# A change to a kernel

A Trainium2 kernel in raw Bass. Each change is traced through the code before it is run; then its result is given, and at the end why.

## The inputs

The reference program's inputs, by name, type and shape:

~~~text
L0_attn_x: float32 [8, 256, 128]
L0_attn_Wq: float32 [128, 128]
L0_attn_bq: float32 [128]
L0_attn_Wkd: float32 [128, 64]
L0_attn_bkd: float32 [64]
L0_attn_Wku: float32 [32, 256]
L0_attn_bku: float32 [256]
L0_attn_Wo: float32 [128, 128]
L0_attn_bo: float32 [128]
L0_ffn_shared_w1: float32 [512, 128]
L0_ffn_shared_b1: float32 [512]
L0_ffn_shared_w2: float32 [128, 512]
L0_ffn_shared_b2: float32 [128]
L0_ffn_router_w: float32 [8, 128]
L0_ffn_router_b: float32 [8]
L0_ffn_spec_w1: float32 [8, 512, 128]
L0_ffn_spec_b1: float32 [8, 512]
L0_ffn_spec_w2: float32 [8, 128, 512]
L0_ffn_spec_b2: float32 [8, 128]
L0_c: float32 [8, 128]
L0_wmod: float32 [128, 768]
L1_attn_alpha: float32 [1, 1, 128]
L1_attn_fc_w: float32 [128, 128]
L1_attn_fc_b: float32 [128]
L1_attn_fc_r_w: float32 [128, 128]
L1_attn_fc_r_b: float32 [128]
L1_attn_fc_i_w: float32 [128, 128]
L1_attn_fc_i_b: float32 [128]
L1_attn_fc_gate_w: float32 [128, 128]
L1_attn_fc_gate_b: float32 [128]
L1_attn_norm_w: float32 [128]
L1_attn_norm2_w: float32 [128]
L1_attn_mlp_gate_w: float32 [384, 128]
L1_attn_mlp_gate_b: float32 [384]
L1_attn_mlp_fc_w: float32 [384, 128]
L1_attn_mlp_fc_b: float32 [384]
L1_attn_out_w: float32 [128, 384]
L1_attn_out_b: float32 [128]
L1_ffn_Wg: float32 [128, 8]
L1_ffn_W1: float32 [8, 128, 256]
L1_ffn_W3: float32 [8, 128, 256]
L1_ffn_W2: float32 [8, 256, 128]
L1_c: float32 [8, 128]
L1_wmod: float32 [128, 768]
~~~

## The kernel

This version passes the check below. Parts that the changes do not touch are left out, as marked.

~~~python
import concourse.bass as bass
from concourse import mybir
from contextlib import ExitStack
TOK, D, BATCHES, SEQ = 2048, 128, 8, 256
BLK, NBLK = 512, 4
HEADS, HD, GROUPS = 16, 8, 4
UNITS = BATCHES * GROUPS
E0, F0 = 9, 512
E1, F1 = 8, 256
SCALE = HD ** -0.5
MASKED = -1e30
VECS = dict(bo=1, bq=4, bk=4, q_sign=1, q_keep=1, k_sign=1, k_keep=1, b1=4 * E0, pb=4, gb=3, fb=3,
            outb=1, alpha=1, norm=1, norm2=1, bkd=1, c=16, prio=8)
MATS = dict(wkd=64, wq=512, wo=512, router=8, wg=8, l1=4 * 128 + 3 * 384)
def columns(widths):
    at, out = 0, {}
    for name, width in widths.items():
        out[name] = at
        at += width
    return out, at
VAT, VN = columns(VECS)
MAT_AT, MN = columns(MATS)
def build(nc, xT, wmod, vecs, mats, kmats, rows, b2, w0, w1, comb0, comb1, outT):
    f32, r32, bf16 = mybir.dt.float32, mybir.dt.float32r, mybir.dt.bfloat16
    ALU, ACT, AX = mybir.AluOpType, mybir.ActivationFunctionType, mybir.AxisListType
    ctx = ExitStack()
    with ctx:
        def sb(name, shape, dt=f32):
            return ctx.enter_context(nc.sbuf_tensor(name, shape, dt))
        def sem(name):
            return ctx.enter_context(nc.semaphore(name))
        def f(ap):
            return ap.bitcast(f32)
        def blk(tile, t, n=BLK):
            return tile[:, t * n:(t + 1) * n]
        X = sb("X", [128, TOK])
        HN = sb("HN", [128, TOK])
        HH = sb("HH", [128, TOK], r32)
        HL = sb("HL", [128, TOK], r32)
        XC = sb("XC", [128, TOK])
        STAT = sb("STAT", [128, TOK])
        AR = sb("AR", [128, 17408])
        RA = sb("RA", [128, 8192], r32)
        WS = sb("WS", [128, 1024])
        WH = sb("WH", [128, 2, 1024], r32)
        WL = sb("WL", [128, 2, 1024], r32)
        V = sb("V", [128, VN])
        M = sb("M", [128, MN])
        LH = sb("LH", [128, MATS["l1"]], r32)
        LL = sb("LL", [128, MATS["l1"]], r32)
        KM = sb("KM", [64, 640])
        ROWS = sb("ROWS", [128, 136])
        B2 = sb("B2", [E0, 128])
        MOD = sb("MOD", [128, 2, 6, 8])
        MC = sb("MC", [128, 2, 2, 8])
        GS = sb("GS", [128, 2, 2, 8])
        GA = sb("GA", [128, 2, 2, 8])
        MG = sb("MG", [128, 2, 2, 8])
        BI = sb("BI", [128, 2, 4])
        SC = sb("SC", [128, 16])
        CON = sb("CON", [128, 4])
        OND = sb("OND", [128, 128])
        IDF = sb("IDF", [128, 128])
        IDB = sb("IDB", [128, 128], bf16)
        MKQ = sb("MKQ", [128, 128], bf16)
        MKK = sb("MKK", [128, 128], bf16)
        SP = sb("SP", [128, 4])
        PS = ctx.enter_context(nc.psum_tensor("PS", [128, 8, 512], f32))
        def vec(name, i=0):
            return V[:, VAT[name] + i:VAT[name] + i + 1]
        def mat(name, i=0, n=128):
            return M[:, MAT_AT[name] + i * n:MAT_AT[name] + (i + 1) * n]
        WMOD = AR[:, 0:1536]
        ON = AR[:, 0:8192].rearrange("p (g n) -> p g n", g=4)
        LAT = AR[0:64, 8192:10240]
        VALL = AR[:, 10240:12288].rearrange("p (i c) -> p i c", i=16)
        PR = AR[:, 12288:15360].rearrange("p (r j n) -> p r j n", r=2, j=4)
        VX = AR[:, 15360:17408].rearrange("p (r k h c) -> p r k h c", r=2, k=2, h=16)
        QX = RA[:, 0:1024].rearrange("p (g n) -> p g n", g=4)
        KX = RA[:, 1024:2048].rearrange("p (g n) -> p g n", g=4)
        QM = RA[:, 2048:2560].rearrange("p (r n) -> p r n", r=2)
        QR = RA[:, 2560:2816]
        KR = RA[:, 2816:3072]
        NMH = RA[:, 3072:3080]
        QT = sb("QT", [128, 256])
        KT = sb("KT", [128, 256])
        NM = sb("NM", [128, 8])
        MP = sb("MP", [128, 2, 128])
        OT = sb("OT", [128, 2, 256])
        SU = sb("SU", [128, 2, 256])
        G = AR[:, 0:2048].rearrange("p (c n) -> p c n", c=4)
        SG = AR[:, 2048:3072].rearrange("p (c n) -> p c n", c=2)
        YW = AR[:, 3072:4096].rearrange("p (r n) -> p r n", r=2)
        ACC = AR[:, 4096:6144]
        WB = AR[:, 6144:10240].rearrange("p (r n) -> p r n", r=2)
        CT = AR[:, 10240:12288]
        GH = RA[:, 0:4096].rearrange("p (r c n) -> p r c n", r=2, c=4)
        GL = RA[:, 4096:8192].rearrange("p (r c n) -> p r c n", r=2, c=4)
        R_, I_, GATE, HS, A_, SA = (AR[:, 2048 * i:2048 * (i + 1)] for i in range(6))
        H2 = AR[:, 12288:14336]
        GG = AR[:, 14336:15872].rearrange("p (c n) -> p c n", c=3)
        PF = AR[:, 15872:17408].rearrange("p (c n) -> p c n", c=3)
        RT = {n: AR[:, 12288 + 128 * i:12416 + 128 * i].rearrange("p (i e) -> p i e", e=8)
              for i, n in enumerate(("lg", "e", "k1", "k2", "e2", "w"))}
        RM = {n: sb("RM_" + n, [128, 16]) for n in ("m", "m1", "km1", "m2", "km2", "den")}
        COMB = sb("COMB", [128, 16, E0])
        in_x, in_vec, in_mod, in_mats, in_k, in_rows = map(
            sem, ("in_x", "in_vec", "in_mod", "in_mats", "in_k", "in_rows"))
        const_done, ident_done, silu_done, mod_psum, mod_done, gate_done, sp_done = map(
            sem, ("const_done", "ident_done", "silu_done", "mod_psum", "mod_done", "gate_done", "sp_done"))
        mean_done, cen_done, sq_done, var_done, lnv_done, rstd_done, nrm_done, hn_done, hh_done, hl_done = map(
            sem, ("mean_done", "cen_done", "sq_done", "var_done", "lnv_done", "rstd_done", "nrm_done",
                  "hn_done", "hh_done", "hl_done"))
        x_upd, y_scaled = sem("x_upd"), sem("y_scaled")
        out_done = sem("out_done")
        kd_done, lat_done, v_psum, vall_done, ones_done = map(
            sem, ("kd_done", "lat_done", "v_psum", "vall_done", "ones_done"))
        (proj_done, qk_evac, qx_ready, s_done, max_done, nmh_done, mp_ready, mt_done, qm_ready, st_done,
         exp_done, pv_done, ot_done, su_done, ls_done, rsx_done, on_done, vx_ready, wo_done) = map(
            sem, ("proj_done", "qk_evac", "qx_ready", "s_done", "max_done", "nmh_done", "mp_ready",
                  "mt_done", "qm_ready", "st_done", "exp_done", "pv_done", "ot_done", "su_done",
                  "ls_done", "rsx_done", "on_done", "vx_ready", "wo_done"))
        l1_split = sem("l1_split")
        bias_done = sem("bias_done")
        p1_psum, p1_done, a_done, sa_done, hsi_done, sqrt_done, s_ready, scan_done, hs2_mul, hs2_done = map(
            sem, ("p1_psum", "p1_done", "a_done", "sa_done", "hsi_done", "sqrt_done", "s_ready", "scan_done",
                  "hs2_mul", "hs2_done"))
        mlp_psum, gg_done, pf_done, ph_done, pl_done, z_psum, z_done = map(
            sem, ("mlp_psum", "gg_done", "pf_done", "ph_done", "pl_done", "z_psum", "z_done"))
        def moe_sems(n):
            names = ("logits", "lg", "exps", "rstep", "comb", "combT", "ct", "stored", "b2_psum", "acc_init",
                     "w_in", "split", "wb_in0", "wb_in1", "h", "act", "prod", "gh", "lo", "y", "ymul", "acc")
            return {k: sem(f"moe{n}_{k}") for k in names}
        moe = [moe_sems(0), moe_sems(1)]
        block = ctx.enter_context(nc.Block())
        def centred(k):
            return {0: 0, 1: 1, 2: 2, 5: 3}[k]
        def split_at(k):
            return {1: 0, 3: 1, 4: 2, 5: 3}[k]
        @block.sync
        def _(sp):
            sp.dma_start(V[:, :], vecs).then_inc(in_vec, 16)
            sp.dma_start(WMOD, wmod).then_inc(in_mod, 16)
            for t in range(NBLK):
                sp.dma_start(blk(X, t), blk(xT, t)).then_inc(in_x, 16)
            sp.dma_start(KM[:, :], kmats).then_inc(in_k, 16)
            sp.dma_start(M[:, :], mats).then_inc(in_mats, 16)
            sp.dma_start(ROWS[:, :], rows).then_inc(in_rows, 16)
            sp.dma_start(B2[:, :], b2).then_inc(in_rows, 16)
            for n, (w, comb, ne, width) in enumerate(((w0, comb0, E0, 1024), (w1, comb1, E1, 768))):
                s = moe[n]
                for e in range(2):
# ... lines 153 to 162 left out
                def later(e, slot):
                    sp.wait_ge(s["split"], 2 * e)
                    sp.dma_start(WS[:, 0:width], w[bass.ds(e, 1), :, :].rearrange("a p n -> p (a n)")).then_inc(s["w_in"], 16)
                    sp.wait_ge(s["ymul"], 4 * e - 4)
                    sp.dma_start(WB[:, slot, :], comb[bass.ds(e, 1), :].to_broadcast([128, TOK])).then_inc(s[f"wb_in{slot}"], 16)
                with sp.Fori(0, 3) as it:
                    for u in range(2):
# ... lines 170 to 177 left out
        def _(gp):
# ... lines 179 to 183 left out
                gp.memset(m[:], 0.0).then_inc(ident_done, 1)
            gp.wait_ge(ident_done, 5)
            for m in (IDF, IDB):
                gp.affine_select(out=m[:, :], in_=m[:, :], compare_op=ALU.not_equal, fill=1.0, base=0,
                                 pattern=[[-1, 128]], channel_multiplier=1).then_inc(ident_done, 1)
            gp.affine_select(out=MKQ[:, :], in_=MKQ[:, :], compare_op=ALU.is_ge, fill=MASKED, base=0,
                             pattern=[[-1, 128]], channel_multiplier=1).then_inc(ident_done, 1)
            gp.affine_select(out=MKK[:, :], in_=MKK[:, :], compare_op=ALU.is_ge, fill=MASKED, base=0,
                             pattern=[[1, 128]], channel_multiplier=-1).then_inc(ident_done, 1)
            gp.memset(VX[:, :, :, :, 0:8], 0.0).then_inc(ones_done, 1)
            gp.memset(VX[:, :, :, :, 8:16], 1.0).then_inc(ones_done, 1)
            gp.memset(VX[:, :, :, :, 16:32], 0.0).then_inc(ones_done, 1)
            gp.wait_ge(in_mats, 16)
            lm = M[:, MAT_AT["l1"]:MAT_AT["l1"] + MATS["l1"]]
            gp.tensor_scalar(LH[:, :], lm, 1.0, 0.0, ALU.mult, ALU.add).then_inc(l1_split, 1)
            gp.wait_ge(l1_split, 1)
            gp.tensor_tensor(out=LL[:, :], in0=lm, in1=f(LH[:, :]), op=ALU.subtract).then_inc(l1_split, 1)
            def split_weights(n, e, slot, width):
                s = moe[n]
                gp.tensor_scalar(WH[:, slot, 0:width], WS[:, 0:width], 1.0, 0.0, ALU.mult, ALU.add)\
                  .then_inc(s["split"], 1)
                gp.wait_ge(s["split"], 2 * e + 1)
                gp.tensor_tensor(out=WL[:, slot, 0:width], in0=WS[:, 0:width], in1=f(WH[:, slot, 0:width]),
                                 op=ALU.subtract).then_inc(s["split"], 1)
            def split_hidden(k, src):
                for t in range(NBLK):
                    if k in (3, 4):
                        gp.wait_ge(nrm_done, 4 * k + t + 1)
                    else:
                        gp.wait_ge(hn_done, 8 * centred(k) + 2 * t + 2)
                    gp.tensor_scalar(blk(HH, t), blk(src, t), 1.0, 0.0, ALU.mult, ALU.add).then_inc(hh_done, 1)
            def experts(n, ne, width):
                s = moe[n]
                def acc(m, t, e=None):
                    gp.wait_ge(s["ymul"], m + 1)
                    if e is not None:
                        gp.wait_ge(s["w_in"], 16 * (e + 1))
                    if not isinstance(m, int) or m > 0:
                        gp.wait_ge(s["acc"], m)
                    gp.tensor_tensor(out=blk(ACC, t), in0=blk(ACC, t), in1=YW[:, t % 2, :], op=ALU.add)\
                      .then_inc(s["acc"], 1)
                gp.wait_ge(s["acc_init"], 4)
                for m in range(8):
                    acc(m, m % 4, 2 + m // 4 if m % 4 == 3 else None)
                    if m % 4 == 3:
                        split_weights(n, 2 + m // 4, m // 4, width)
                with gp.Fori(1, 3) as it:
                    for u in range(8):
                        acc(8 * it + u, u % 4, 2 * it + 2 + u // 4 if u % 4 == 3 else None)
                        if u % 4 == 3:
                            split_weights(n, 2 * it + 2 + u // 4, u // 4, width)
                for m in range(24, 4 * ne):
                    acc(m, m % 4, 8 if m == 27 and ne == 9 else None)
                    if m == 27 and ne == 9:
                        split_weights(n, 8, 0, width)
            for e in range(2):
                gp.wait_ge(moe[0]["w_in"], 16 * (e + 1))
                split_weights(0, e, e, 1024)
            split_hidden(1, HN)
            experts(0, E0, 1024)
            gp.wait_ge(moe[0]["y"], 4 * E0)
            for e in range(2):
                gp.wait_ge(moe[1]["w_in"], 16 * (e + 1))
                split_weights(1, e, e, 768)
            split_hidden(3, XC)
# ... lines 249 to 262 left out
        def _(act):
            def norm_stats(k, src):
                eps = CON[:, 1:2] if k in (3, 4) else CON[:, 0:1]
                def square(t):
                    if k in (0, 1, 2, 5):
                        act.wait_ge(cen_done, 4 * centred(k) + t + 1)
                    elif k == 3:
                        act.wait_ge(hn_done, 16 + 2 * t + 2)
                    else:
                        act.wait_ge(hs2_done, t + 1)
                    if k > 0:
                        act.wait_ge(nrm_done, 4 * (k - 1) + t + 1)
                    act.activation(blk(STAT, t), blk(src, t), ACT.Square).then_inc(sq_done, 1)
                def inverse(t):
                    act.wait_ge(var_done, 4 * k + t + 1)
                    act.activation(blk(STAT, t), PS[:, 4 + t, :], ACT.Ln, bias=eps).then_inc(lnv_done, 1)
                    act.wait_ge(lnv_done, 4 * k + t + 1)
                    act.activation(blk(STAT, t), blk(STAT, t), ACT.Exp, scale=-0.5).then_inc(rstd_done, 1)
                act.preload_act_table_set("natural_log_exp_and_others")
                for t in range(NBLK):
# ... lines 283 to 286 left out
            def router_exp(n):
                s = moe[n]
                act.wait_ge(s["lg"], 3)
                act.activation(RT["e"][:, :, :], RT["lg"][:, :, :], ACT.Exp).then_inc(s["exps"], 1)
            act.wait_ge(in_vec, 16)
            act.activation(SC[:, :], V[:, VAT["c"]:VAT["c"] + 16], ACT.Silu).then_inc(silu_done, 1)
            act.activation(SP[:, 0:1], vec("alpha"), ACT.Abs).then_inc(sp_done, 1)
            act.wait_ge(sp_done, 1)
            act.activation(SP[:, 1:2], SP[:, 0:1], ACT.Exp, scale=-1.0).then_inc(sp_done, 1)
            act.wait_ge(sp_done, 2)
            act.wait_ge(const_done, 4)
# ... lines 298 to 303 left out
            def evac_proj(n, g):
                act.wait_ge(proj_done, n + 1)
                if not (isinstance(n, int) and n == 0):
                    act.wait_ge(qx_ready, 2 * n)
                act.activation(QT[:, :], PS[:, 6, 0:256], ACT.Identity, bias=vec("bq", g)).then_inc(qk_evac, 1)
                act.activation(KT[:, :], PS[:, 6, 256:512], ACT.Identity, bias=vec("bk", g)).then_inc(qk_evac, 1)
                act.wait_ge(qk_evac, 4 * n + 2)
                act.activation(QR, QT[:, :], ACT.Copy, scale=vec("q_sign")).then_inc(qk_evac, 1)
                act.activation(KR, KT[:, :], ACT.Copy, scale=vec("k_sign")).then_inc(qk_evac, 1)
            def exps(n, n0, halves):
                for h in halves:
                    act.wait_ge(st_done, 2 * n + h + 1)
                    if n0 >= 2:
                        act.wait_ge(pv_done, n - 1)
                    act.activation(PR[:, n0 % 2, 2 * h:2 * h + 2, :], PS[:, 2 + 2 * h:4 + 2 * h, 0:384],
                                   ACT.Exp, scale=SCALE).then_inc(exp_done, 1)
            def evac_out(n, n0):
                act.wait_ge(pv_done, n + 1)
                if n0 >= 2:
                    act.wait_ge(on_done, n - 1)
                act.activation(OT[:, n0 % 2, :], PS[:, 7, 0:256], ACT.Copy).then_inc(ot_done, 1)
            def recip(n, n0):
                act.wait_ge(su_done, n + 1)
                act.activation(SU[:, n0 % 2, :], SU[:, n0 % 2, :], ACT.Ln).then_inc(ls_done, 1)
                act.wait_ge(ls_done, n + 1)
                act.activation(SU[:, n0 % 2, :], SU[:, n0 % 2, :], ACT.Exp, scale=-1.0).then_inc(rsx_done, 1)
            def step(n0, it=0):
                n = n0 + 8 * it
                exps(n, n0, (0,))
                if n0 + 2 < UNITS:
                    evac_proj(n + 2, (n0 + 2) % 4)
                exps(n, n0, (1,))
                if n0 >= 1:
                    evac_out(n - 1, n0 - 1)
                if n0 >= 2:
                    recip(n - 2, n0 - 2)
# ... lines 340 to 388 left out
            for t in range(NBLK):
                act.wait_ge(p1_done, t + 1)
                act.activation(blk(A_, t), blk(R_, t), ACT.Exp, scale=SP[:, 3:4]).then_inc(a_done, 1)
            for t in range(NBLK):
                act.wait_ge(sa_done, 2 * t + 2)
# ... lines 394 to 405 left out
            def silus(m, m0):
                for c in range(2):
                    act.wait_ge(s1["h"], 2 * m + c + 1)
                    if m0 >= 1:
                        act.wait_ge(s1["prod"], 2 * m - 2 + c + 1)
                    act.activation(SG[:, c, :], PS[:, c, :], ACT.Silu).then_inc(s1["act"], 1)
                for c in range(2):
                    act.wait_ge(s1["prod"], 2 * m + c + 1)
                    if m0 >= 2:
                        act.wait_ge(s1["y"], m - 1)
                    act.activation(GH[:, m0 % 2, c, :], G[:, c, :], ACT.Copy).then_inc(s1["gh"], 1)
# ... lines 417 to 422 left out
        def _(dve):
            def centre(k):
                for t in range(NBLK):
                    dve.wait_ge(mean_done, 4 * centred(k) + t + 1)
                    dve.tensor_tensor(out=blk(XC, t), in0=blk(X, t), in1=PS[:, t, :], op=ALU.subtract)\
                       .then_inc(cen_done, 1)
            def normalise(k):
                layer, which = k // 2 if k < 5 else 1, {0: 0, 1: 1, 2: 0, 5: 1}[k]
                for t in range(NBLK):
                    dve.wait_ge(rstd_done, 4 * k + t + 1)
                    dve.tensor_tensor(out=blk(HN, t), in0=blk(XC, t), in1=blk(STAT, t), op=ALU.mult)\
                       .then_inc(nrm_done, 1)
                    dve.wait_ge(nrm_done, 4 * k + t + 1)
                    for b in (2 * t, 2 * t + 1):
                        dve.tensor_scalar(blk(HN, b, SEQ), blk(HN, b, SEQ), MC[:, layer, which, b:b + 1],
                                          MOD[:, layer, 3 * which, b:b + 1], ALU.mult, ALU.add)\
                           .then_inc(hn_done, 1)
            def rms(k, src, weight):
                for t in range(NBLK):
                    dve.wait_ge(rstd_done, 4 * k + t + 1)
                    dve.scalar_tensor_tensor(out=blk(XC, t), in0=blk(src, t), scalar=vec(weight),
                                             in1=blk(STAT, t), op0=ALU.mult, op1=ALU.mult)\
                       .then_inc(nrm_done, 1)
            def rest(k, src):
                for t in range(NBLK):
                    dve.wait_ge(hh_done, 4 * split_at(k) + t + 1)
                    dve.tensor_tensor(out=blk(HL, t), in0=blk(src, t), in1=f(blk(HH, t)), op=ALU.subtract)\
                       .then_inc(hl_done, 1)
            def residual_acc(n, s, ne):
                for t in range(NBLK):
                    dve.wait_ge(s["acc"], 4 * ne - 3 + t)
                    for b in (2 * t, 2 * t + 1):
                        ins = dve.scalar_tensor_tensor(out=blk(X, b, SEQ), in0=blk(ACC, b, SEQ),
                                                       scalar=MG[:, n, 1, b:b + 1], in1=blk(X, b, SEQ),
                                                       op0=ALU.mult, op1=ALU.add)
                    ins.then_inc(x_upd, 1)
            def route(n, ne):
                s = moe[n]
# ... lines 461 to 464 left out
                def each(x):
                    return x.unsqueeze(2).to_broadcast([128, 16, 8])
                def link(ins, name="rstep"):
                    count[0] += name == "rstep"
                    ins.then_inc(s[name], 1)
                    if name == "rstep":
                        dve.wait_ge(s[name], count[0])
# ... lines 472 to 481 left out
                dve.wait_ge(s["lg"], 2)
                dve.tensor_tensor(out=lg, in0=lg, in1=each(m), op=ALU.subtract).then_inc(s["lg"], 1)
                dve.wait_ge(s["exps"], 1)
                link(dve.tensor_reduce(m1, e, axis=AX.X, op=ALU.max))
# ... lines 486 to 505 left out
            def moe_scale(s, m, m0, pair, slot):
                dve.wait_ge(s["y"], m + 1)
                dve.wait_ge(s[f"wb_in{slot}"], 16 * (pair + 1))
                if m0 >= 2:
                    dve.wait_ge(s["acc"], m - 1)
                t = m0 % 4
                dve.tensor_tensor(out=YW[:, m0 % 2, :], in0=PS[:, 4 + m0 % 2, :],
                                  in1=WB[:, slot, t * BLK:(t + 1) * BLK], op=ALU.mult).then_inc(s["ymul"], 1)
# ... lines 514 to 545 left out
            def join(n, g):
                dve.wait_ge(qk_evac, 4 * n + 4)
                if not isinstance(n, int) or n >= 4:
                    dve.wait_ge(st_done, 2 * n - 6)
                dve.scalar_tensor_tensor(out=QX[:, g, :], in0=QT[:, :], scalar=vec("q_keep"), in1=f(QR),
                                         op0=ALU.mult, op1=ALU.add).then_inc(qx_ready, 1)
                dve.scalar_tensor_tensor(out=KX[:, g, :], in0=KT[:, :], scalar=vec("k_keep"), in1=f(KR),
                                         op0=ALU.mult, op1=ALU.add).then_inc(qx_ready, 1)
            nmv = NM[:, :].rearrange("p (q j) -> p q j", q=2)
            def maxima(n, n0):
                if n0 >= 1:
                    dve.wait_ge(mp_ready, 2 * n)
                for h in range(2):
                    dve.wait_ge(s_done, 2 * n + h + 1)
                    dve.tensor_reduce(nmv[:, 0, 2 * h:2 * h + 2], PS[:, 0:2, 0:128], axis=AX.X, op=ALU.max,
                                      negate=True).then_inc(max_done, 1)
                    dve.tensor_reduce(nmv[:, 1, 2 * h:2 * h + 2], PS[:, 0:2, 128:384], axis=AX.X, op=ALU.max,
                                      negate=True).then_inc(max_done, 1)
                dve.wait_ge(max_done, 4 * n + 4)
                dve.tensor_copy(NMH, NM[:, :]).then_inc(nmh_done, 1)
                dve.wait_ge(nmh_done, n + 1)
                if n0 >= 1:
                    dve.wait_ge(mt_done, n)
                dve.tensor_copy(MP[:, :, 24::32], f(NMH).rearrange("p (q j) -> p q j", q=2)).then_inc(mp_ready, 1)
                dve.tensor_tensor(out=MP[:, :, 25::32], in0=nmv, in1=f(NMH).rearrange("p (q j) -> p q j", q=2),
                                  op=ALU.subtract).then_inc(mp_ready, 1)
            def with_max(n, n0):
                dve.wait_ge(mt_done, n + 1)
                if n0 >= 2:
                    dve.wait_ge(st_done, 2 * n - 2)
                dve.tensor_tensor(out=QM[:, n0 % 2, :], in0=f(QX[:, n0 % 4, :]), in1=PS[:, 0, 0:256], op=ALU.add)\
                   .then_inc(qm_ready, 1)
            def spread_sum(n, n0):
                if n0 == 0:
                    dve.wait_ge(ot_done, n + 1)
                dve.stream_shuffle(SU[:, n0 % 2, :], OT[:, n0 % 2, :], [8] * 32).then_inc(su_done, 1)
            def divide(n, n0, it):
                dve.wait_ge(rsx_done, n + 1)
                if n0 + 1 < UNITS:
                    dve.wait_ge(ot_done, n + 2)
                if n0 >= 1:
                    dve.wait_ge(on_done, n)
                dve.tensor_tensor(out=ON[:, n0 % 4, bass.ds((2 * it + n0 // 4) * SEQ, SEQ)],
                                  in0=OT[:, n0 % 2, :], in1=SU[:, n0 % 2, :], op=ALU.mult).then_inc(on_done, 1)
            def place_values(b, b0):
                if b0 >= 2:
                    dve.wait_ge(pv_done, 4 * b - 4)
                for kt in range(2):
                    ins = dve.tensor_copy(VX[:, b0 % 2, kt, :, 0:8],
                                          VALL[:, bass.ds(2 * b + kt, 1), :].rearrange("p a (h c) -> p (a h) c", c=8))
                    ins.then_inc(vx_ready, 1)
            def step(n0, it=0):
                n = n0 + 8 * it
                if n0 + 1 < UNITS:
                    maxima(n + 1, n0 + 1)
                if n0 + 2 < UNITS:
                    join(n + 2, (n0 + 2) % 4)
                if n0 % 4 == 2 and n0 // 4 + 1 < BATCHES:
                    place_values(2 * it + n0 // 4 + 1, n0 // 4 + 1)
                if n0 + 1 < UNITS:
                    with_max(n + 1, n0 + 1)
                if n0 >= 2:
                    divide(n - 2, n0 - 2, it)
                if n0 >= 1:
                    spread_sum(n - 1, n0 - 1)
            dve.wait_ge(ones_done, 3)
            dve.wait_ge(vall_done, 4)
            place_values(0, 0)
            dve.wait_ge(ident_done, 9)
            join(0, 0)
            maxima(0, 0)
            join(1, 1)
            with_max(0, 0)
            for n in range(4):
                step(n)
            with dve.Fori(0, 3) as it:
                for u in range(8):
                    step(4 + u, it)
            for n in range(28, UNITS):
                step(n)
            divide(30, 30, 0)
            spread_sum(31, 31)
            divide(31, 31, 0)
# ... lines 629 to 643 left out
            def lower0(m, m0):
                for c in range(4):
                    dve.wait_ge(s["act"], 2 * (4 * m + c + 1))
                    if m0 >= 2:
                        dve.wait_ge(s["y"], m - 1)
                    dve.tensor_tensor(out=GL[:, m0 % 2, c, :], in0=G[:, c, :], in1=f(GH[:, m0 % 2, c, :]),
                                      op=ALU.subtract).then_inc(s["lo"], 1)
            lower0(0, 0)
            for m in range(8):
# ... lines 653 to 690 left out
            def mlp_mid(t):
# ... lines 692 to 698 left out
                for c in range(3):
                    i = 3 * t + c
                    dve.wait_ge(ph_done, i + 1)
                    dve.tensor_tensor(out=GL[:, t % 2, c, :], in0=PF[:, c, :], in1=f(GH[:, t % 2, c, :]),
                                      op=ALU.subtract).then_inc(pl_done, 1)
            def mlp_out(t):
                dve.wait_ge(z_psum, t + 1)
                dve.scalar_tensor_tensor(out=blk(XC, t), in0=PS[:, 6 + t % 2, :], scalar=vec("outb"),
                                         in1=blk(H2, t), op0=ALU.add, op1=ALU.add).then_inc(z_done, 1)
                dve.wait_ge(z_done, t + 1)
                for b in (2 * t, 2 * t + 1):
                    ins = dve.scalar_tensor_tensor(out=blk(X, b, SEQ), in0=blk(XC, b, SEQ),
                                                   scalar=MG[:, 1, 0, b:b + 1], in1=blk(X, b, SEQ),
                                                   op0=ALU.mult, op1=ALU.add)
                ins.then_inc(x_upd, 1)
            mlp_mid(0)
            for t in range(NBLK):
# ... lines 716 to 723 left out
            def middle1(m, m0):
# ... lines 725 to 730 left out
                for c in range(2):
# ... lines 732 to 734 left out
                    dve.tensor_tensor(out=GL[:, m0 % 2, c, :], in0=G[:, c, :], in1=f(GH[:, m0 % 2, c, :]),
                                      op=ALU.subtract).then_inc(s1["lo"], 1)
            middle1(0, 0)
            for m in range(8):
# ... lines 739 to 750 left out
        def _(pe):
            def three(out, wh, wl, xh, xl, first, last):
                pe.matmul(out, wh, xh, start=first, stop=False)
                pe.matmul(out, wl, xh, start=False, stop=False)
                return pe.matmul(out, wh, xl, start=False, stop=last)
            def means(k):
                for t in range(NBLK):
                    if k == 0:
                        pe.wait_ge(in_x, 16 * NBLK)
                    else:
                        pe.wait_ge(x_upd, 4 * centred(k) + t - 3)
                    pe.matmul(PS[:, t, :], OND[:, :], blk(X, t), start=True, stop=True).then_inc(mean_done, 1)
            def variances(k):
                for t in range(NBLK):
                    pe.wait_ge(sq_done, 4 * k + t + 1)
                    pe.matmul(PS[:, 4 + t, :], OND[:, :], blk(STAT, t), start=True, stop=True)\
                      .then_inc(var_done, 1)
            def router(n, name, ne):
                s = moe[n]
                pe.wait_ge(cen_done, 4 * centred(1 if n == 0 else 5) + 4)
                for i in range(16):
                    if i % 4 == 0:
                        pe.wait_ge(hn_done, 8 * centred(1 if n == 0 else 5) + i // 2 + 2)
                    mm = pe.matmul(PS[:, 0, 8 * i:8 * i + 8], HN[:, 128 * i:128 * i + 128], mat(name, 0, 8),
                                   start=True, stop=True)
                mm.then_inc(s["logits"], 1)
                return s
            def routes_out(n, ne):
                s = moe[n]
                pe.wait_ge(s["comb"], 2 if ne == 9 else 1)
                for i in range(16):
                    mm = pe.transpose(PS[0:ne, i // 4, 128 * (i % 4):128 * (i % 4) + 128], COMB[:, i, 0:ne],
                                      IDF[:, :])
                    if i % 4 == 3:
                        mm.then_inc(s["combT"], 1)
            pe.wait_ge(in_mod, 16)
            pe.wait_ge(silu_done, 1)
            for layer in range(2):
                for i in range(6):
                    mm = pe.matmul(PS[:, 7, 48 * layer + 8 * i:48 * layer + 8 * i + 8],
                                   WMOD[:, 768 * layer + 128 * i:768 * layer + 128 * i + 128],
                                   SC[:, 8 * layer:8 * layer + 8], start=True, stop=True)
            mm.then_inc(mod_psum, 1)
            pe.wait_ge(const_done, 4)
            means(0)
# ... lines 796 to 803 left out
            for i in range(16):
# ... lines 805 to 808 left out
                if i % 4 == 3:
                    mm.then_inc(v_psum, 1)
            def project(n, n0, it):
                g, cols = n0 % 4, bass.ds((2 * it + n0 // 4) * SEQ, SEQ)
                if n0 >= 1:
                    pe.wait_ge(qk_evac, 4 * n)
                pe.matmul(PS[:, 6, 0:256], mat("wq", g), HN[:, cols], start=True, stop=True)
                pe.matmul(PS[:, 6, 256:512], KM[:, 128 * g:128 * g + 128], LAT[:, cols], start=True, stop=True)\
                  .then_inc(proj_done, 1)
            def diagonal(bank):
                return PS[:, bank, :].rearrange("p (a b) -> p a b", b=256)[:, :, 0:128]
            def mask(m):
                return m[:, :].unsqueeze(1).to_broadcast([128, 2, 128])
            def scores(n, n0, h):
                g = n0 % 4
                if h == 0:
                    pe.wait_ge(qx_ready, 2 * n + 2)
                    if n0 >= 1:
                        pe.wait_ge(max_done, 4 * n)
                        pe.wait_ge(qm_ready, n)
                else:
                    pe.wait_ge(max_done, 4 * n + 2)
                for j in range(2):
                    r = slice(64 * h + 32 * j, 64 * h + 32 * j + 32)
                    pe.matmul(PS[:, j, 0:128], QX[r, g, 0:128], KX[r, g, 0:128], start=True, stop=False)
                    pe.matmul(PS[:, j, 128:384], QX[r, g, 128:256], KX[r, g, :], start=False, stop=False)
                for j in range(2):
                    mm = pe.matmul(diagonal(j), IDB[:, :], mask(MKQ), start=False, stop=True)
                mm.then_inc(s_done, 1)
            def scores_t(n, n0, h):
                g = n0 % 4
                if h == 0:
                    pe.wait_ge(qm_ready, n + 1)
                if n0 >= 1:
                    pe.wait_ge(exp_done, 2 * n - 1 + h)
                for j in range(2):
                    r = slice(64 * h + 32 * j, 64 * h + 32 * j + 32)
                    bank = 2 + 2 * h + j
                    pe.matmul(PS[:, bank, 0:256], KX[r, g, 0:128], QM[r, n0 % 2, :], start=True, stop=False)
                    pe.matmul(PS[:, bank, 256:384], KX[r, g, 128:256], QM[r, n0 % 2, 128:256],
                              start=False, stop=False)
                for j in range(2):
                    mm = pe.matmul(diagonal(2 + 2 * h + j), IDB[:, :], mask(MKK), start=False, stop=True)
                mm.then_inc(st_done, 1)
            def values(n, n0, it):
                b0 = n0 // 4
                pe.wait_ge(exp_done, 2 * n + 2)
                pe.wait_ge(vx_ready, 2 * (2 * it + b0) + 2)
                if n0 >= 1:
                    pe.wait_ge(ot_done, n)
                for j in range(4):
                    head, rows = 4 * (n0 % 4) + j, slice(32 * j, 32 * j + 32)
                    pe.matmul(PS[rows, 7, 0:256], VX[:, b0 % 2, 0, head, :], PR[:, n0 % 2, j, 0:256],
                              start=True, stop=False)
                    mm = pe.matmul(PS[rows, 7, 128:256], VX[:, b0 % 2, 1, head, :], PR[:, n0 % 2, j, 256:384],
                                   start=False, stop=True)
                mm.then_inc(pv_done, 1)
            def maxima_t(n, n0):
                pe.wait_ge(mp_ready, 2 * n + 2)
                for q in range(2):
                    mm = pe.transpose(PS[:, 0, 128 * q:128 * q + 128], MP[:, q, :], IDF[:, :])
                mm.then_inc(mt_done, 1)
            def step(n0, it=0):
                n = n0 + 8 * it
                if n0 + 1 < UNITS:
                    scores(n + 1, n0 + 1, 0)
                scores_t(n, n0, 0)
                if n0 + 2 < UNITS:
                    project(n + 2, n0 + 2, it)
                if n0 + 1 < UNITS:
                    scores(n + 1, n0 + 1, 1)
                scores_t(n, n0, 1)
                if n0 >= 1:
                    values(n - 1, n0 - 1, it)
                if n0 + 1 < UNITS:
                    maxima_t(n + 1, n0 + 1)
            pe.wait_ge(vall_done, 4)
# ... lines 886 to 899 left out
            for t in range(NBLK):
                pe.wait_ge(on_done, 32)
                for g in range(4):
                    mm = pe.matmul(PS[:, t, :], mat("wo", g), ON[:, g, t * BLK:(t + 1) * BLK],
                                   start=(g == 0), stop=(g == 3))
                mm.then_inc(wo_done, 1)
            means(1)
            variances(1)
# ... lines 908 to 914 left out
            def hidden0(m, m0, c):
                slot, t = m0 // 4 % 2, m0 % 4
                w = slice(128 * c, 128 * c + 128)
                if m0 >= 1:
                    pe.wait_ge(s["act"], 2 * (4 * m - 3 + c))
                three(PS[:, c, :], WH[:, slot, w], WL[:, slot, w], blk(HH, t), blk(HL, t), True, True)\
                    .then_inc(s["h"], 1)
            def output0(m, m0, c):
                slot = m0 // 4 % 2
                w = slice(512 + 128 * c, 640 + 128 * c)
                pe.wait_ge(s["lo"], 4 * m + c + 1)
                if c == 0 and m0 >= 2:
                    pe.wait_ge(s["ymul"], m - 1)
                mm = three(PS[:, 4 + m0 % 2, :], WH[:, slot, w], WL[:, slot, w], GH[:, m0 % 2, c, :],
                           GL[:, m0 % 2, c, :], c == 0, c == 3)
                if c == 3:
                    mm.then_inc(s["y"], 1)
            def step0(m, m0, e_next, ahead=True):
                if ahead and m0 % 4 == 3:
                    pe.wait_ge(s["split"], 2 * e_next + 2)
                for c in range(4):
                    if ahead:
                        hidden0(m + 1, m0 + 1, c)
                    output0(m, m0, c)
# ... lines 939 to 966 left out
            def mlp_hidden(t):
                for c in range(3):
                    i = 3 * t + c
                    pe.wait_ge(hl_done, 8 + t + 1)
                    if t >= 1:
                        pe.wait_ge(pf_done, i - 2)
                    for which in range(2):
                        w = slice(512 + 384 * which + 128 * c, 640 + 384 * which + 128 * c)
                        mm = three(PS[:, 3 * which + c, :], LH[:, w], LL[:, w], blk(HH, t), blk(HL, t), True, True)
                    mm.then_inc(mlp_psum, 1)
            def mlp_output(t):
                if t >= 2:
                    pe.wait_ge(z_done, t - 1)
                for c in range(3):
                    pe.wait_ge(pl_done, 3 * t + c + 1)
                    w = slice(1280 + 128 * c, 1408 + 128 * c)
                    mm = three(PS[:, 6 + t % 2, :], LH[:, w], LL[:, w], GH[:, t % 2, c, :], GL[:, t % 2, c, :],
                               c == 0, c == 2)
                mm.then_inc(z_psum, 1)
            pe.wait_ge(lnv_done, 20)
            mlp_hidden(0)
# ... lines 988 to 996 left out
            def hidden1(m, m0, c):
                slot, t = m0 // 4 % 2, m0 % 4
                if m0 >= 1:
                    pe.wait_ge(s1["act"], 2 * m - 1 + c)
                    pe.wait_ge(s1["prod"], 2 * m - 1 + c)
                for which in range(2):
                    w = slice(256 * which + 128 * c, 256 * which + 128 * c + 128)
                    mm = three(PS[:, 2 * which + c, :], WH[:, slot, w], WL[:, slot, w], blk(HH, t), blk(HL, t),
                               True, True)
                mm.then_inc(s1["h"], 1)
            def output1(m, m0, c):
                slot = m0 // 4 % 2
                w = slice(512 + 128 * c, 640 + 128 * c)
                pe.wait_ge(s1["lo"], 2 * m + c + 1)
                if c == 0 and m0 >= 2:
                    pe.wait_ge(s1["ymul"], m - 1)
                mm = three(PS[:, 4 + m0 % 2, :], WH[:, slot, w], WL[:, slot, w], GH[:, m0 % 2, c, :],
                           GL[:, m0 % 2, c, :], c == 0, c == 1)
                if c == 1:
                    mm.then_inc(s1["y"], 1)
            def step1(m, m0, e_next, ahead=True):
                if ahead and m0 % 4 == 3:
                    pe.wait_ge(s1["split"], 2 * e_next + 2)
                for c in range(2):
                    if ahead:
                        hidden1(m + 1, m0 + 1, c)
                    output1(m, m0, c)
# ... lines 1024 to 1035 left out
def layouts(inputs):
# ... lines 1037 to 1039 left out
    def heads(v, parts):
        v = v.reshape(v.shape[:-1] + (4, 4, 1, 8))
        out = np.zeros(v.shape[:-2] + (4, 8), f4)
        out[..., :parts, :] = v
        return out.reshape(out.shape[:-4] + (4, 128))
    vecs = np.zeros((128, VN), f4)
    def put(name, v):
        v = v.reshape(v.shape[0], -1)
        vecs[:v.shape[0], VAT[name]:VAT[name] + v.shape[1]] = v
# ... lines 1049 to 1051 left out
    row = np.arange(128) % 32 // 8
    b1 = np.concatenate([a["L0_ffn_spec_b1"], a["L0_ffn_shared_b1"][None]])
    put("bo", a["L0_attn_bo"])
    put("bq", heads(a["L0_attn_bq"], 3).T)
    put("bk", bk.T)
    put("q_sign", np.array([1, -1, 1, 1], f4)[row])
    put("q_keep", np.array([0, 1, 0, 0], f4)[row])
    put("k_sign", np.array([1, 1, -1, 1], f4)[row])
    put("k_keep", np.array([0, 0, 1, 0], f4)[row])
    put("b1", b1.reshape(E0, 4, 128).transpose(2, 0, 1))
    put("pb", np.stack([a[f"L1_attn_fc_{n}"] for n in ("r_b", "i_b", "gate_b", "b")], 1))
    put("gb", a["L1_attn_mlp_gate_b"].reshape(3, 128).T)
    put("fb", a["L1_attn_mlp_fc_b"].reshape(3, 128).T)
    put("outb", a["L1_attn_out_b"])
    put("alpha", a["L1_attn_alpha"].reshape(128))
    put("norm", a["L1_attn_norm_w"])
    put("norm2", a["L1_attn_norm2_w"])
    put("bkd", a["L0_attn_bkd"])
    put("c", np.concatenate([a["L0_c"], a["L1_c"]]).T)
    put("prio", np.tile(np.arange(8, 0, -1, dtype=f4), (128, 1)))
    wo = np.zeros((128, 4, 128), f4)
    for j in range(4):
        wo[32 * j:32 * j + 8] = a["L0_attn_Wo"].reshape(4, 4, 8, 128)[:, j].transpose(1, 0, 2)
    l1 = [a[f"L1_attn_fc_{n}"].T for n in ("r_w", "i_w", "gate_w", "w")]
    l1 += [a["L1_attn_mlp_gate_w"].T, a["L1_attn_mlp_fc_w"].T,
           a["L1_attn_out_w"].T.reshape(3, 128, 128).transpose(1, 0, 2).reshape(128, 384)]
    mats = np.concatenate([a["L0_attn_Wkd"], heads(a["L0_attn_Wq"], 3).reshape(128, 512), wo.reshape(128, 512),
                           a["L0_ffn_router_w"].T, a["L1_ffn_Wg"]] + l1, 1)
    wk = np.concatenate([heads(a["L0_attn_Wku"][:, :128], 3).reshape(32, 512), a["L0_attn_Wku"][:, 128:]], 1)
    rows = np.concatenate([a["L0_attn_bku"][128:], a["L0_ffn_router_b"]])
    up = np.concatenate([a["L0_ffn_spec_w1"], a["L0_ffn_shared_w1"][None]]).transpose(0, 2, 1)
    down = np.concatenate([a["L0_ffn_spec_w2"], a["L0_ffn_shared_w2"][None]]).transpose(0, 2, 1)
    down = down.reshape(E0, 4, 128, 128).transpose(0, 2, 1, 3).reshape(E0, 128, 512)
    down1 = a["L1_ffn_W2"].reshape(E1, 2, 128, 128).transpose(0, 2, 1, 3).reshape(E1, 128, 256)
    return dict(
        xT=a["L0_attn_x"].reshape(TOK, D).T,
        wmod=np.concatenate([a["L0_wmod"], a["L1_wmod"]], 1),
        vecs=vecs,
        mats=mats,
        kmats=np.concatenate([wk, wk]),
        rows=np.tile(rows, (128, 1)),
        b2=np.concatenate([a["L0_ffn_spec_b2"], a["L0_ffn_shared_b2"][None]]),
        w0=np.concatenate([up, down], 2),
        w1=np.concatenate([a["L1_ffn_W1"], a["L1_ffn_W3"], down1], 2),
    )
def kernel(**inputs):
# ... lines 1098 to 1102 left out
    for name, value in layouts(inputs).items():
        value = np.ascontiguousarray(value)
        arrays[f"in_{name}"] = value
        args.append(nc.dram_tensor(f"in_{name}", value.shape, mybir.dt.from_np(value.dtype),
                                   kind="ExternalInput").ap())
    for n, ne in enumerate((E0, E1)):
        args.append(nc.dram_tensor(f"comb_{n}", (ne, TOK), mybir.dt.float32, kind="Internal").ap())
    args.append(nc.dram_tensor("out_xT", (D, TOK), mybir.dt.float32, kind="ExternalOutput").ap())
# ... lines 1111 to 1114 left out
~~~

## The check

Each version is built for the chip and then run in the instruction-level simulator with its race detector on. The run must end, and the outputs must be finite and agree with the reference within bounds. A version can fail by a data race, a semaphore race, a deadlock, NaN or inf, wrong values, a read of memory that it has not written, or a refusal by the build. The simulator fills memory that was never written with NaN and refuses most reads of bytes that still belong to an earlier tile. The race detector takes semaphore waits and drains, with what follows from them, as order. Queue order serves between TensorE's matmuls and transposes, except in the row-tile case below; on another engine it does not order a compute instruction's write after an earlier compute instruction's read, whatever the distance. It also counts as data races, when nothing orders them, two engines on one PSUM bank and 32-partition quadrant, reads included; two matmuls from different row tiles of one tiling mode into one bank and quadrant; and two Pool instructions in which different Q7 cores both read or both write the same 16 partitions, the cores being counted from each operand's start partition. A wait on an engine's compute instruction covers its earlier compute instructions. Most reads of SBUF or PSUM bytes last written under another tensor's name are refused, padding included.

## Change 1, to the kernel above

~~~diff
--- before.py
+++ after.py
@@ -75,13 +75,15 @@
         LAT = AR[0:64, 8192:10240]
         VALL = AR[:, 10240:12288].rearrange("p (i c) -> p i c", i=16)
         PR = AR[:, 12288:15360].rearrange("p (r j n) -> p r j n", r=2, j=4)
-        VX = AR[:, 15360:17408].rearrange("p (r k h c) -> p r k h c", r=2, k=2, h=16)
+        VX = (HH, HL)
+        PL = (WH, WL)
         QX = RA[:, 0:1024].rearrange("p (g n) -> p g n", g=4)
         KX = RA[:, 1024:2048].rearrange("p (g n) -> p g n", g=4)
         QM = RA[:, 2048:2560].rearrange("p (r n) -> p r n", r=2)
         QR = RA[:, 2560:2816]
         KR = RA[:, 2816:3072]
         NMH = RA[:, 3072:3080]
+        PH = RA[:, 3080:6152].rearrange("p (r j n) -> p r j n", r=2, j=4)
         QT = sb("QT", [128, 256])
         KT = sb("KT", [128, 256])
         NM = sb("NM", [128, 8])
@@ -120,6 +122,7 @@
             sem, ("proj_done", "qk_evac", "qx_ready", "s_done", "max_done", "nmh_done", "mp_ready",
                   "mt_done", "qm_ready", "st_done", "exp_done", "pv_done", "ot_done", "su_done",
                   "ls_done", "rsx_done", "on_done", "vx_ready", "wo_done"))
+        hi_done, lower_done = sem("hi_done"), sem("lower_done")
         l1_split = sem("l1_split")
         bias_done = sem("bias_done")
         p1_psum, p1_done, a_done, sa_done, hsi_done, sqrt_done, s_ready, scan_done, hs2_mul, hs2_done = map(
@@ -133,6 +136,11 @@
             return {k: sem(f"moe{n}_{k}") for k in names}
         moe = [moe_sems(0), moe_sems(1)]
         block = ctx.enter_context(nc.Block())
+        def values_of(kt, a, b):
+            return VX[kt][:, :].rearrange("p (h c) -> p h c", c=128)[:, :, 96 + a:96 + b]
+        def lower_of(n0, h):
+            return PL[n0 % 2][:, :, :].rearrange("p r n -> p (r n)")[:, 768 * h:768 * h + 768]\
+                .rearrange("p (j n) -> p j n", j=2)
         def centred(k):
             return {0: 0, 1: 1, 2: 2, 5: 3}[k]
         def split_at(k):
@@ -190,9 +198,11 @@
                              pattern=[[-1, 128]], channel_multiplier=1).then_inc(ident_done, 1)
             gp.affine_select(out=MKK[:, :], in_=MKK[:, :], compare_op=ALU.is_ge, fill=MASKED, base=0,
                              pattern=[[1, 128]], channel_multiplier=-1).then_inc(ident_done, 1)
-            gp.memset(VX[:, :, :, :, 0:8], 0.0).then_inc(ones_done, 1)
-            gp.memset(VX[:, :, :, :, 8:16], 1.0).then_inc(ones_done, 1)
-            gp.memset(VX[:, :, :, :, 16:32], 0.0).then_inc(ones_done, 1)
+            for kt in range(2):
+                gp.memset(f(VX[kt][:, :]), 0.0).then_inc(ones_done, 1)
+            gp.wait_ge(ones_done, 2)
+            for kt in range(2):
+                gp.memset(f(values_of(kt, 16, 24)), 1.0).then_inc(ones_done, 1)
             gp.wait_ge(in_mats, 16)
             lm = M[:, MAT_AT["l1"]:MAT_AT["l1"] + MATS["l1"]]
             gp.tensor_scalar(LH[:, :], lm, 1.0, 0.0, ALU.mult, ALU.add).then_inc(l1_split, 1)
@@ -236,6 +246,25 @@
                     acc(m, m % 4, 8 if m == 27 and ne == 9 else None)
                     if m == 27 and ne == 9:
                         split_weights(n, 8, 0, width)
+            def lower(n, n0):
+                for h in range(2):
+                    if h == 0:
+                        gp.wait_ge(exp_done, 3 * n + 2)
+                    else:
+                        gp.wait_ge(hi_done, n + 1)
+                    if n0 >= 2:
+                        gp.wait_ge(pv_done, n - 1)
+                    gp.tensor_tensor(out=lower_of(n0, h), in0=PR[:, n0 % 2, 2 * h:2 * h + 2, :],
+                                     in1=f(PH[:, n0 % 2, 2 * h:2 * h + 2, :]), op=ALU.subtract)\
+                      .then_inc(lower_done, 1)
+            for n in range(4):
+                lower(n, n)
+            with gp.Fori(0, 3) as it:
+                for u in range(8):
+                    lower(8 * it + 4 + u, 4 + u)
+            for n in range(28, UNITS):
+                lower(n, n)
+            gp.wait_ge(pv_done, UNITS)
             for e in range(2):
                 gp.wait_ge(moe[0]["w_in"], 16 * (e + 1))
                 split_weights(0, e, e, 1024)
@@ -315,8 +344,9 @@
                     act.wait_ge(st_done, 2 * n + h + 1)
                     if n0 >= 2:
                         act.wait_ge(pv_done, n - 1)
-                    act.activation(PR[:, n0 % 2, 2 * h:2 * h + 2, :], PS[:, 2 + 2 * h:4 + 2 * h, 0:384],
-                                   ACT.Exp, scale=SCALE).then_inc(exp_done, 1)
+                    for out in (PR, PH)[:2 - h]:
+                        act.activation(out[:, n0 % 2, 2 * h:2 * h + 2, :], PS[:, 2 + 2 * h:4 + 2 * h, 0:384],
+                                       ACT.Exp, scale=SCALE).then_inc(exp_done, 1)
             def evac_out(n, n0):
                 act.wait_ge(pv_done, n + 1)
                 if n0 >= 2:
@@ -578,7 +608,7 @@
             def spread_sum(n, n0):
                 if n0 == 0:
                     dve.wait_ge(ot_done, n + 1)
-                dve.stream_shuffle(SU[:, n0 % 2, :], OT[:, n0 % 2, :], [8] * 32).then_inc(su_done, 1)
+                dve.stream_shuffle(SU[:, n0 % 2, :], OT[:, n0 % 2, :], [16] * 32).then_inc(su_done, 1)
             def divide(n, n0, it):
                 dve.wait_ge(rsx_done, n + 1)
                 if n0 + 1 < UNITS:
@@ -588,27 +618,37 @@
                 dve.tensor_tensor(out=ON[:, n0 % 4, bass.ds((2 * it + n0 // 4) * SEQ, SEQ)],
                                   in0=OT[:, n0 % 2, :], in1=SU[:, n0 % 2, :], op=ALU.mult).then_inc(on_done, 1)
             def place_values(b, b0):
-                if b0 >= 2:
-                    dve.wait_ge(pv_done, 4 * b - 4)
+                if b0 >= 1:
+                    dve.wait_ge(pv_done, 4 * b)
                 for kt in range(2):
-                    ins = dve.tensor_copy(VX[:, b0 % 2, kt, :, 0:8],
-                                          VALL[:, bass.ds(2 * b + kt, 1), :].rearrange("p a (h c) -> p (a h) c", c=8))
-                    ins.then_inc(vx_ready, 1)
+                    own = VALL[:, bass.ds(2 * b + kt, 1), :].rearrange("p a (h c) -> p (a h) c", c=8)
+                    dve.tensor_copy(values_of(kt, 0, 8), own).then_inc(vx_ready, 1)
+                dve.wait_ge(vx_ready, 4 * b + 2)
+                for kt in range(2):
+                    own = VALL[:, bass.ds(2 * b + kt, 1), :].rearrange("p a (h c) -> p (a h) c", c=8)
+                    dve.tensor_tensor(out=values_of(kt, 8, 16), in0=own, in1=f(values_of(kt, 0, 8)),
+                                      op=ALU.subtract).then_inc(vx_ready, 1)
+            def upper(n, n0):
+                dve.wait_ge(exp_done, 3 * n + 3)
+                if n0 >= 2:
+                    dve.wait_ge(pv_done, n - 1)
+                dve.tensor_copy(PH[:, n0 % 2, 2:4, :], PR[:, n0 % 2, 2:4, :]).then_inc(hi_done, 1)
             def step(n0, it=0):
                 n = n0 + 8 * it
                 if n0 + 1 < UNITS:
                     maxima(n + 1, n0 + 1)
                 if n0 + 2 < UNITS:
                     join(n + 2, (n0 + 2) % 4)
-                if n0 % 4 == 2 and n0 // 4 + 1 < BATCHES:
-                    place_values(2 * it + n0 // 4 + 1, n0 // 4 + 1)
                 if n0 + 1 < UNITS:
                     with_max(n + 1, n0 + 1)
+                upper(n, n0)
+                if n0 % 4 == 0 and n0 > 0:
+                    place_values(2 * it + n0 // 4, n0 // 4)
                 if n0 >= 2:
                     divide(n - 2, n0 - 2, it)
                 if n0 >= 1:
                     spread_sum(n - 1, n0 - 1)
-            dve.wait_ge(ones_done, 3)
+            dve.wait_ge(ones_done, 4)
             dve.wait_ge(vall_done, 4)
             place_values(0, 0)
             dve.wait_ge(ident_done, 9)
@@ -840,7 +880,7 @@
                 if h == 0:
                     pe.wait_ge(qm_ready, n + 1)
                 if n0 >= 1:
-                    pe.wait_ge(exp_done, 2 * n - 1 + h)
+                    pe.wait_ge(exp_done, 3 * n - 1 + h)
                 for j in range(2):
                     r = slice(64 * h + 32 * j, 64 * h + 32 * j + 32)
                     bank = 2 + 2 * h + j
@@ -851,17 +891,18 @@
                     mm = pe.matmul(diagonal(2 + 2 * h + j), IDB[:, :], mask(MKK), start=False, stop=True)
                 mm.then_inc(st_done, 1)
             def values(n, n0, it):
-                b0 = n0 // 4
-                pe.wait_ge(exp_done, 2 * n + 2)
-                pe.wait_ge(vx_ready, 2 * (2 * it + b0) + 2)
+                pe.wait_ge(lower_done, 2 * n + 2)
+                pe.wait_ge(vx_ready, 4 * (2 * it + n0 // 4) + 4)
                 if n0 >= 1:
                     pe.wait_ge(ot_done, n)
                 for j in range(4):
-                    head, rows = 4 * (n0 % 4) + j, slice(32 * j, 32 * j + 32)
-                    pe.matmul(PS[rows, 7, 0:256], VX[:, b0 % 2, 0, head, :], PR[:, n0 % 2, j, 0:256],
-                              start=True, stop=False)
-                    mm = pe.matmul(PS[rows, 7, 128:256], VX[:, b0 % 2, 1, head, :], PR[:, n0 % 2, j, 256:384],
-                                   start=False, stop=True)
+                    at = 128 * (4 * (n0 % 4) + j) + 96 - 32 * j
+                    for i, part in enumerate((PH[:, n0 % 2, j, :], lower_of(n0, j // 2)[:, j % 2, :])):
+                        first, last = i == j == 0, i == 1 and j == 3
+                        pe.matmul(PS[:, 7, 0:256], VX[0][:, at:at + 128], part[:, 0:256],
+                                  start=first, stop=False)
+                        mm = pe.matmul(PS[:, 7, 128:256], VX[1][:, at:at + 128], part[:, 256:384],
+                                       start=False, stop=last)
                 mm.then_inc(pv_done, 1)
             def maxima_t(n, n0):
                 pe.wait_ge(mp_ready, 2 * n + 2)
@@ -1071,7 +1112,8 @@
     put("prio", np.tile(np.arange(8, 0, -1, dtype=f4), (128, 1)))
     wo = np.zeros((128, 4, 128), f4)
     for j in range(4):
-        wo[32 * j:32 * j + 8] = a["L0_attn_Wo"].reshape(4, 4, 8, 128)[:, j].transpose(1, 0, 2)
+        rows = a["L0_attn_Wo"].reshape(4, 4, 8, 128)[:, j].transpose(1, 0, 2)
+        wo[32 * j:32 * j + 16] = np.concatenate([rows, rows])
     l1 = [a[f"L1_attn_fc_{n}"].T for n in ("r_w", "i_w", "gate_w", "w")]
     l1 += [a["L1_attn_mlp_gate_w"].T, a["L1_attn_mlp_fc_w"].T,
            a["L1_attn_out_w"].T.reshape(3, 128, 128).transpose(1, 0, 2).reshape(128, 384)]
~~~

### Trace

1. The diff in order.
 - `VX = (HH, HL)`, `PL = (WH, WL)`, and `PH` = RA columns 3080:6152. AR 15360:17408 is no longer used for values.
 - New semaphores `hi_done`, `lower_done`; helpers `values_of`, `lower_of`.
 - Pool: four memsets on HH/HL; a `lower` loop before the weight splits; a wait on `pv_done` 32.
 - ScalarE: `exps` makes three outputs per unit instead of two.
 - VectorE: shuffle row 16, split `place_values` (single buffer, moved), new `upper`, `ones_done` 4.
 - TensorE: `scores_t` waits 3n-1+h; `values` becomes 16 full-height matmuls into bank 7.
 - Host: `wo` rows duplicated.

2. Shapes. `PH` has 2·4·384 = 3072 columns and 3080+3072 = 6152, after `NMH` at 3072:3080. `lower_of` flattens 2·1024 = 2048 columns; h=1 ends at 1536, and each half is 2×384. `values_of` views 2048 as 16 heads of 128, with columns 96 to 120 filled. No SBUF tensor is added. The declared semaphores come to 113, plus two, below the 256 on the core, of which some are reserved.

3. Does the window `at = 128*head + 96 - 32*j` catch another head? For j=0, head 12: 1632:1760, holding head 12's values at relative 0 and head 13's columns 0:96, which are zero. For j=3, head 15: 1920:2048, with values at relative 96. For j=1, head 13: 1728:1856, values at relative 32. Nothing passes 2048, and each window puts one head in quadrant j with zeros elsewhere. The zeros and ones come from Pool: `gp.memset(f(VX[kt][:, :]), 0.0)`, then `gp.wait_ge(ones_done, 2)`, then ones at 16:24. VectorE waits for `ones_done` 4 before its first copy.

4. Accumulation in bank 7. The first matmul (i=j=0) has `start=True` on columns 0:256 over all 128 partitions. The PSUM page says `first_mm` clears the whole bank on the quadrants written, then overwrites; all later ones have `start=False` and add on 0:256 or 128:256, where bits are set. The other heads add zeros outside their quadrant. Contraction is over 128 partitions, so no two row tiles meet in this bank. `pe.wait_ge(ot_done, n)` keeps the ScalarE reader of unit n-1 away.

5. Values. Rows 0:8 get P·Vhi, 8:16 P·Vlo, 16:24 the sum, 24:32 zero. `[16] * 32` spreads a sum row of each quadrant, so every divisor is positive. `wo[32*j:32*j+16]` takes `[rows, rows]` of shape 16×4×128, adding hi and lo. The name `rows` is reassigned by the later `rows = np.concatenate(...)` before use, so the shadowing is harmless.

6. `exp_done` counting. Unit n yields 3n+1 (PR h0), 3n+2 (PH h0), 3n+3 (PR h1). `scores_t(n, h=0)` needs banks 2 and 3 free of unit n-1: 3(n-1)+2 = 3n-1. For h=1: 3n = 3(n-1)+3. For n=1: 2 and 3; n=31: 92 and 93. Both reads are covered. `lower` h=0 waits 3n+2; `upper` waits 3n+3. No other printed wait uses this semaphore; the lines left out on ScalarE and TensorE are not guessed at.

7. Can `PR`, `PH` or `PL` be overwritten while read? Slot n%2 is rewritten by unit n after `pv_done` n-1, which is values(n-2). That waited `lower_done` 2(n-2)+2, so Pool's reads of PR and PH for n-2 are over, and h=1 waited `hi_done`, so the VectorE read of PR is over too. ScalarE, VectorE and Pool all carry the `pv_done` n-1 wait from n0=2 on. `values(n)` on `lower_done` 2n+2 follows both PH writers: h0 through 3n+2, h1 through `hi_done` n+1.

8. Single-buffered values. In step 4 `place_values(1)` waits `pv_done` 4; the loop gives b=1,2 / 3,4 / 5,6 and step 28 gives 7, waiting 28. Reuse of columns 0:8 after VectorE's own subtract of batch b-1 is not left to queue order: values(4b-4) waited `vx_ready` 4(b-1)+4, so `pv_done` 4b carries it. Inside a batch, `dve.wait_ge(vx_ready, 4*b+2)` orders the subtract after both copies. values(4) needs `vx_ready` 8, the full batch 1 count.

9. Deadlock on the moved work? TensorE step 4: values(3) needs lower(3), thus `hi_done` 4 from `upper(3)` in VectorE step 3. `upper(3)` needs exps(3,1), fed by scores_t(3,1) in TensorE step 3, and follows with_max(4), which needs maxima_t(4) after values(2). values(2) needs `upper(2)` from VectorE step 2. In step 4, with_max(5) follows maxima_t(5), itself after values(3), so `pv_done` 4 is met by then. `upper(4)` needs scores_t(4,1), which needs only maxima(5) h=0, issued earlier in the same VectorE step. exps(4) needs `pv_done` 3. divide(2) needs `ot_done` 4 and `rsx_done` 3, both after values(3). Every edge points back.

10. First trip: exps(0) and (1) have no slot wait. upper(0) comes after with_max(1), which needs maxima_t(1) in TensorE step 0; that step has no values call. values(0) in step 1 then needs lower(0), fed by upper(0) in step 0. Last: step 31 runs upper(31), Pool runs lower(31), and the final values call is among lines left out.

11. Pool now delays `split_weights(0, ...)`. Does attention need those splits? Printed attention code waits on no `moe[0]` semaphore, and the sync queue's attention inputs were issued before the weight loads. Before WH/WL change use, `gp.wait_ge(pv_done, UNITS)` says TensorE has finished with PL and HH/HL. HH is then rewritten by Pool in `split_hidden(1, HN)`, and HL by VectorE after `hh_done`. VectorE's subtract reads of HH are covered through `vx_ready` 32.

12. GH and GL later overlay PH in the same tensor RA. Their writers follow hidden-layer matmuls that need Pool's splits, past `pv_done` 32. Names stay RA, HH, HL, WH, WL, so the bytes keep their owners.

13. Operand legality. Pool touches only SBUF here. All Pool operands start at partition 0, so each core keeps its own 16 partitions. The new matmul pairs are float32r on both sides. Is the float32-view memset of HH/HL a trouble for float32r matmuls? Zeros and ones are exact in any rounding; the Trainium skill does not say whether a builder asks for a rounded producer, so this remains a residual risk rather than a finding.

14. Weighing: no race, stuck wait or wrong value appears in the printed lines. The riskiest new access is the single-buffered rewrite of HH/HL columns, closed by `dve.wait_ge(pv_done, 4 * b)`; the float32-view memset is the remaining doubt. The forecast is a pass.

Verdict before the run: it passes the check (chance of passing: 80 in 100).

### Result

The version passed the check.

## Why change 1 passed

A near version deadlocked:

~~~text
DeadlockException: Deadlock detected!
simulate(): machine quiescent with 40 timeline(s) still parked — deadlock:
  core 0 I-226: parked on SemWait { wait: SyncWait { sync_type: semaphore, id: 150, ant_name: Some("hi_done"), wait_mode: sem_ge_imm, wait_value: Some(1), wait_reg: None }, receive_overhead_ns: 35 }
  core 0 I-2393: parked on SemWait { wait: SyncWait { sync_type: semaphore, id: 141, ant_name: Some("exp_done"), wait_mode: sem_ge_imm, wait_value: Some(3), wait_reg: None }, receive_overhead_ns: 7 }
[cut]
~~~

From that version to this one:

~~~diff
--- before.py
+++ after.py
@@ -642,6 +642,5 @@
                 if n0 + 1 < UNITS:
                     with_max(n + 1, n0 + 1)
-                if n0 >= 1:
-                    upper(n, n0)
+                upper(n, n0)
                 if n0 % 4 == 0 and n0 > 0:
                     place_values(2 * it + n0 // 4, n0 // 4)
@@ -658,5 +657,4 @@
             join(1, 1)
             with_max(0, 0)
-            upper(0, 0)
             for n in range(4):
                 step(n)
~~~

Splitting the second half of the probabilities puts a ScalarE result into VectorE's in-order queue: `upper` waits `dve.wait_ge(exp_done, 3 * n + 3)`. It could most easily have broken at unit 0. What keeps it right is the place of `upper(n, n0)` in `step`, after `maxima(n + 1, n0 + 1)` and `with_max(n + 1, n0 + 1)`.

The near version called `upper(0, 0)` straight after `with_max(0, 0)`, before any step. It waits for `exp_done` 3, the exponential of unit 0's second half, which needs `st_done` 2 from `scores_t(0, 0, 1)`. On TensorE that call sits behind `scores(1, 1, 1)`, whose `pe.wait_ge(max_done, 4 * n + 2)` asks for 6. `maxima(0, 0)` gives only 4; the rest comes from `maxima(1, 1)`, queued behind the parked `upper(0, 0)`. That closes a cycle.

The message fits: I-2393 waits `exp_done` 3 (VectorE's `upper`), and I-226 waits `hi_done` 1 (Pool's `lower(0, 0)`, second half). TensorE parked at `max_done` 6 is likely, since the list is cut.

In the passing order, `with_max(1, 1)` already waits for `maxima_t(1, 1)`, queued after `scores_t(0, 0, 1)`. The rule comes from the code's waits plus each engine's in-order instruction stream.

On a chip. No chip run of this version is shown, and a pass in the simulator leaves that open.

The trace in hindsight. The forecast was right. Steps 9 and 10 decided it; step 10 follows unit 0, where the near version hung: "upper(0) comes after with_max(1), which needs maxima_t(1) in TensorE step 0".

Step 9 is false in one word: scores_t(4,1) "needs only maxima(5) h=0". It also waits `exp_done` 3·4-1+1 = 12, and sits behind project(6), which waits `qk_evac` 24. Neither depends on `upper(4)`, so the conclusion stands.

The other counts hold, among them 113 semaphores, 92 and 93 for unit 31, and `vx_ready` 32. Steps 6, 10 and 12 touch left-out lines (other `exp_done` waits, the final values call, the layer 0 writers of GH). Step 13's open doubt is settled for build and simulator: the float32-view memset is accepted.

To carry over. When a change adds a wait on another engine's result to an in-order queue, trace the first unit: list what the producer's chain is queued behind on every engine, and check that none of it needs a later instruction of the waiting queue.
